# A change to a kernel

A Trainium2 kernel in Tile for eight cores. Each change is traced through the code before it is run; then its result is given, and at the end why.

## The inputs

From the reference program:

~~~python
kernel_name = 'mk_prb_d1_jaxref_r4_53ed4b'
~~~

The reference program's inputs, by name, type and shape, before any split over the cores:

~~~text
L0_attn_x: bfloat16 [4, 2048, 256]
L0_attn_w_in: bfloat16 [768, 256]
L0_attn_b_in: bfloat16 [768]
L0_attn_w_out: bfloat16 [256, 256]
L0_attn_b_out: bfloat16 [256]
L0_ffn_router_w: bfloat16 [32, 256]
L0_ffn_router_b: bfloat16 [32]
L0_ffn_weights1: bfloat16 [32, 256, 64]
L0_ffn_bias1: bfloat16 [32, 64]
L0_ffn_weights2: bfloat16 [32, 64, 256]
L0_ffn_bias2: bfloat16 [32, 256]
~~~

## The kernel

This version passes the check below.

~~~python
import numpy as np
from concourse import mybir, bass
from concourse.libnrt import get_dma_mask_from_physical, PhysicalAddress, logical_to_physical_core_id
BF = mybir.dt.bfloat16
F16 = mybir.dt.float16
F32 = mybir.dt.float32
U16 = mybir.dt.uint16
I32 = mybir.dt.int32
ET = mybir.EngineType
OP = mybir.AluOpType
AF = mybir.ActivationFunctionType
AX = mybir.AxisListType
C = 48
E = 32
NS = E * C
NT = 1024
NEG = -1.0e9
BIG = 1.0e30
ENG = dict(zip("adg", ("xev01 xev00 xev10 xev11 ohtc0 xnev00 xnev01 ohtc1 idxd0 ve0 xnev11 ye0011 ye0000 ye0111 ye0100 ye0101 qe1 ye1000 ye1001 ye1010 ye1011 ye1111 ye1110 ye1100 mte0 ve1 ote0 ote1", "xn02 z0 xn01 xn03 xn00 sl0 cs0 xn12 xn13 xn10 sl1 xnev10 cs1 qe0 idxd1 ye0010 ye0001 ye0110 ye1101 poe mte1", "ta0 tb0 ta1 tb1 z1 dd0 oht0 oht1 dd1 xn11")))
ENG = {n: k for k, v in ENG.items() for n in v.split()}
STORES = "o02 o01 o03 r02 r01 r03 o11 o12 o13 r11 r12 o00 r13 o10 r00 r10"
ORDER = """
w4 bn00 bn01 bn03 wrt xtr01 bn02 wrc xtr00 xev01 gate sum w1 ag0 sumc xtr10 bn12 std0 xtr11 w3 bn11
xev00 bn10 bn13 xev10 ta0 lg0 rstd0 ag1 pw0 tb0 xev11 tu0 pw1 xn02 ta1 pwe01 z0 lg1 w4 std1 xn01 mx0
pwe00 tu1 tb1 pwe11 oh0 pwe02 xn03 z1 rank0 xn00 pwe10 ohtr0 dd0 rm0 ohtc0 xntr00 mx1 pwe12 oht0 rk0
xntr01 w1 oh1 xnev00 q480 rank1 oht1 kd0 xnev01 cn rstd1 idx0 dd1 sl0 cm bqp ca ohtr1 vm0 xn11 i160
ohtc1 flm kd1 rep0 cs0 qm0 xn12 idxd0 rm1 ve0 xn13 g00 rk1 km0 xn10 q481 xntr11 idx1 xnev11 ovf ke0
g01 xntr10 i161 sl1 f100 xnev10 cs1 qe0 rep1 f101 rl00 idxd1 g10 icm1 f2001 rl01 idxc1 f2000 ye0011
ye0010 icm0 f2011 ye0000 idxc0 km1 g11 ye0001 ye0111 ye0110 sm0 ke1 f2010 mx03 qm1 ye0100 mx01
ye0101 f110 qe1 mx02 c0 mx00 sm1 rl10 f2100 mx13 f111 ye1000 mx11 ye1001 f2101 mx10 rl11 fn02 fn01
ye1010 out02 f2111 ye1011 out01 fn03 ye1111 X02 f2110 out03 X01 mt0 ye1110 ye1101 ye1100 X03 fn00
vm1 mte0 out00 c1 po mx12 ve1 pm0 poe mt1 w2 ex00 ex03 mte1 ex02 fn11 pm1 out11 ex01 X11 pv00 pv01
ex10 fn12 fn13 out12 ex13 pv02 pv10 pv03 out13 fn10 w1 ex11 X12 orc0 X13 onm0 ex12 pv11 pv13 out10
ot0 pv12 w1 ote0 orc1 onm1 pr0 ot1 w2 pra0 ote1 X00 pr1 pra1 X10
"""
def input_shard_spec():
    return {"L0_attn_x": (("core_a", "core_b"), "hbm", None)}
def _bf16_bits(a):
    u = np.ascontiguousarray(a, dtype=np.float32).view(np.uint32)
    return ((u + 0x7FFF + ((u >> 16) & 1)) >> 16).astype(np.uint16)
def _f16_bits(a):
    return np.ascontiguousarray(a, dtype=np.float16).view(np.uint16)
def _consts():
    p = np.arange(128)[:, None]
    q = np.arange(128)[None, :]
    one = np.ones((128, 1))
    parts = [
        ("ident", _bf16_bits(p == q), BF),
        ("tri", _bf16_bits(p < q), BF),
        ("desc", _f16_bits(one * (32 - np.arange(32))[None, :]), F16),
        ("e48", _f16_bits(one * (48 * np.arange(32))[None, :]), F16),
        ("i48", _f16_bits(one * np.arange(48)[None, :]), F16),
        ("tok", _f16_bits(p + 128 * np.arange(4)[None, :]), F16),
        ("m16", _f16_bits(p % 16 == q % 16), F16),
        ("a8", _f16_bits(p // 16 == np.arange(8)[None, :]), F16),
        ("mask", _bf16_bits(np.where(q <= p % 32, 0.0, NEG)[:, 0:32]), BF),
        ("maskT", _bf16_bits(np.where(p % 32 <= q, 0.0, NEG)[:, 0:32]), BF),
        ("qcon", _bf16_bits(np.where(p == 0, 1.0, (p < 4) & (q // 32 < p))), BF),
        ("kcon", _bf16_bits(np.where(p % 32 == 16, 1.0, np.where((p % 32 > 16) & (p % 32 < 20) & (p % 32 - 16 == q // 32), NEG, 0.0))), BF),
    ]
    off, cols = {}, []
    n = 0
    for name, a, dt in parts:
        off[name] = (n, a.shape[1], dt)
        cols.append(a)
        n += a.shape[1]
    return np.concatenate(cols, axis=1), off
def kernel(tc, ins, outs):
    nc = tc.nc
    out = outs[0]
    x = ins["L0_attn_x"]
    xv = x[:, :, :].rearrange("a n c -> (a n) c").rearrange("(s p j) c -> s p j c", p=128, j=4)
    outv = out[:, :, :].rearrange("b (s p j) c -> (b s) p j c", p=128, j=4).rearrange("(q t) p j c -> q t p j c", t=2)
    carr, coff = _consts()
    cdram = nc.inline_tensor(carr, name="consts47")
    selq = _bf16_bits(np.arange(16)[:, None] == (np.arange(16 * C)[None, :] // C))
    sdram = nc.inline_tensor(selq, name="selq47")
    crow = np.arange(512)[None, :] % 32
    qrows = nc.inline_tensor(_bf16_bits(crow == 17 + np.arange(3)[:, None]), name="qrows47")
    TT = nc.vector.tensor_tensor
    with tc.sbuf_pool(name="sb", bufs=1) as pool, tc.psum_pool(name="ps", bufs=1) as pp:
        every = [[pool.tile([128, 7, 256], BF, name=f"every{s}{j}") for j in range(4)] for s in range(2)]
        xt = pool.tile([128, 2, 4, 256], BF, name="xt")
        res = pool.tile([128, 2, 4, 256], BF, name="res")
        nA = coff["mask"][0]
        cstA = pool.tile([128, nA], U16, name="cstA")
        cstB = pool.tile([128, carr.shape[1] - nA], U16, name="cstB")
        ones = pool.tile([128, 128], BF, name="ones")
        def K(name):
            o, n, dt = coff[name]
            return (cstA[:, o:o + n] if o < nA else cstB[:, o - nA:o - nA + n]).bitcast(dt)
        def bank(dt=F32, tag="m"):
            return pp.tile([128, 512 if dt is F32 else 1024], dt, tag=tag, name=tag, bufs=1 if tag == "w" else 7)
        ident = K("ident")
        wr = pool.tile([32, 256], BF, name="wr")
        rb = pool.tile([128, 32], BF, name="rb")
        win = pool.tile([128, 6, 256], BF, name="win")
        wout = pool.tile([128, 2, 256], BF, name="wout")
        w1 = pool.tile([128, 32, 128], BF, name="w1")
        w2 = pool.tile([128, 16, 256], BF, name="w2")
        b1 = pool.tile([16, 128], BF, name="b1")
        selb = pool.tile([16, 16 * C], U16, name="selb")
        b2b = pool.tile([128, 4, 256], BF, name="b2b")
        bin_ = pool.tile([128, 768], BF, name="bin")
        bo = pool.tile([128, 256], BF, name="bo")
        gate = pool.tile([128, 128], BF, name="gate")
        epst = pool.tile([128, 1], F32, name="epst")
        dum = pool.tile([128, 1], F32, name="dum")
        xT = pool.tile([128, 2, 2, 512], BF, name="xT")
        xn = pool.tile([128, 2, 4, 256], BF, name="xn")
        S2 = range(2)
        xnT = [pool.tile([128, 512, 2], BF, name=f"xnT{s}") for s in S2]
        xs = [[pool.tile([128, NS // 2, 2], BF, name=f"xs{s}{h}") for h in S2] for s in S2]
        ys = [pool.tile([128, NS + 4, 2], BF, name=f"ys{s}") for s in S2]
        yt = [pool.tile([128, 516, 2], BF, name=f"yt{s}") for s in S2]
        h = [pool.tile([128, 16, C], BF, name=f"h{s}") for s in S2]
        idxd = [pool.tile([128, NS // 16], U16, name=f"idxd{s}") for s in S2]
        idxc = [pool.tile([128, 33], U16, name=f"idxc{s}") for s in S2]
        ohT = [pool.tile([128, 128], BF, name=f"ohT{s}") for s in S2]
        mv = [pool.tile([128, 4, 2], F32, name=f"mv{s}") for s in S2]
        lnv = [pool.tile([128, 4], F32, name=f"lnv{s}") for s in S2]
        rstd = [pool.tile([128, 4], F32, name=f"rstd{s}") for s in S2]
        std = [pool.tile([128, 4], F32, name=f"std{s}") for s in S2]
        st = [pool.tile([128, 4, 6], F32, name=f"st{s}") for s in S2]
        ta = [pool.tile([128, 4, 32], F32, name=f"ta{s}") for s in S2]
        tb = [pool.tile([128, 4, 32], F32, name=f"tb{s}") for s in S2]
        z = [pool.tile([128, 4, 32], F32, name=f"z{s}") for s in S2]
        oha = pool.tile([128, 2, 4, 32], BF, name="oha")
        oh = [oha[:, s] for s in S2]
        cnt = pool.tile([128, 8], F32, name="cnt")
        xz = [pool.tile([128, 4, 32], F32, name=f"xz{s}") for s in S2]
        oht = [pool.tile([128, 4, 32], F16, name=f"oht{s}") for s in S2]
        q48 = [pool.tile([128, 4, 48], F16, name=f"q48{s}") for s in S2]
        i16s = [pool.tile([16, NS // 16], F16, name=f"i16s{s}") for s in S2]
        cs = [pool.tile([128, 4, 8], F16, name=f"cs{s}") for s in S2]
        mx = [pool.tile([128, 4], F32, name=f"mx{s}") for s in S2]
        kd = [pool.tile([128, 4], F32, name=f"kd{s}") for s in S2]
        rk = [pool.tile([128, 2, 4], F32, name=f"rk") ][0]
        si = [pool.tile([128, 4], F32, name=f"si{s}") for s in S2]
        flag = pool.tile([128, 1], I32, name="flag")
        wrT = pool.tile([128, 2, 32], BF, name="wrT")
        sb_ = pool.tile([128, 32], F32, name="sbc")
        wq = pool.tile([128, 2, 16, 32], BF, name="wq")
        wk = pool.tile([128, 2, 16, 32], BF, name="wk")
        wv = pool.tile([128, 2, 256], BF, name="wv")
        woT = pool.tile([128, 2, 256], BF, name="woT")
        bqp = pool.tile([128, 16, 32], BF, name="bqp")
        xa0 = pool.tile([128, 2, 256], F32, name="xa0")
        qT = [pool.tile([128, 4, 128], BF, name=f"qT{s}") for s in S2]
        kT = [pool.tile([128, 4, 128], BF, name=f"kT{s}") for s in S2]
        va = [pool.tile([128, 16, 17], BF, name=f"va{s}") for s in S2]
        nm = [pool.tile([128, 4, 128], BF, name=f"nm{s}") for s in S2]
        qm = [pool.tile([128, 4, 128], BF, name=f"qm{s}") for s in S2]
        pe = [pool.tile([128, 16, 128], BF, name=f"pe{s}") for s in S2]
        rs = [pool.tile([128, 16], F32, name=f"rs{s}") for s in S2]
        ob = [pool.tile([128, 16, 16], BF, name=f"ob{s}") for s in S2]
        obT = [pool.tile([128, 2, 128], BF, name=f"obT{s}") for s in S2]
        def loads():
            w1v = w1[:].rearrange("p e (k h) -> p e k h", k=2)
            w1d_ = ins["L0_ffn_weights1"][:, :, :].rearrange("e (p k) h -> p e k h", k=2)
            w2d_ = ins["L0_ffn_weights2"][:, :, :].rearrange("(q r) h c -> (r h) q c", r=2)
            nc.sync.dma_start(out=xt[:, 0, 0:2], in_=xv[0][:, 0:2])
            nc.sync.dma_start(out=xt[:, 0, 2:4], in_=xv[0][:, 2:4])
            nc.vector.memset(bqp[:].bitcast(F32), 0.0)
            nc.vector.memset(bin_[:].bitcast(F32)[:, 256:384], 0.0)
            nc.scalar.dma_start(out=cstA[:], in_=cdram[:, 0:nA])
            nc.scalar.dma_start(out=wr[:], in_=ins["L0_ffn_router_w"][:, :])
            nc.scalar.dma_start(out=rb[:], in_=ins["L0_ffn_router_b"][:].partition_broadcast(128))
            nc.sync.dma_start(out=xt[:, 1], in_=xv[1])
            nc.sync.dma_start(out=cstB[:], in_=cdram[:, nA:])
            nc.sync.dma_start(out=bqp[1:4].bitcast(U16), in_=qrows[:, :].rearrange("r (h d) -> r h d", d=32))
            nc.sync.dma_start(out=bin_[0:1, :], in_=ins["L0_attn_b_in"][:].unsqueeze(0))
            nc.gpsimd.memset(epst[:], 1e-5)
            nc.gpsimd.memset(ones[:], 1.0)
            nc.scalar.preload_act_table_set("natural_log_exp_and_others")
            nc.scalar.dma_start(out=win[:], in_=ins["L0_attn_w_in"][:, :].rearrange("(i p) c -> p i c", p=128))
            nc.sync.dma_start(out=w1v[:, 0:16], in_=w1d_[:, 0:16])
            nc.gpsimd.dma_start(out=b1[:], in_=ins["L0_ffn_bias1"][:, :].rearrange("(q r) h -> q (r h)", r=2))
            nc.gpsimd.dma_start(out=selb[:], in_=sdram[:, :])
            nc.gpsimd.memset(bo[:].bitcast(F32), 0.0)
            nc.gpsimd.dma_start(out=bo[0:1, :], in_=ins["L0_attn_b_out"][:].unsqueeze(0))
            nc.gpsimd.memset(b2b[:].bitcast(F32), 0.0)
            nc.sync.dma_start(out=w2[:, 0:8], in_=w2d_[:, 0:8])
            nc.sync.dma_start(out=w1v[:, 16:32], in_=w1d_[:, 16:32])
            nc.sync.dma_start(out=w2[:, 8:16], in_=w2d_[:, 8:16])
            for j in range(4):
                nc.sync.dma_start(out=b2b[32 * j:32 * j + 32, j, :], in_=ins["L0_ffn_bias2"][:, :])
            nc.sync.dma_start(out=wout[:], in_=ins["L0_attn_w_out"][:, :].rearrange("(i p) c -> p i c", p=128))
        def memsets():
            f = lambda ap: nc.gpsimd.memset(ap, 0.0)
            f(wq[:].bitcast(F32)[:, :, :, 8:16])
            f(wk[:].bitcast(F32)[:, :, :, 8:16])
            for s in S2:
                nc.gpsimd.memset(idxc[s][:, 32:33], 0)
                f(nm[s][:].bitcast(F32))
                f(ys[s][:].bitcast(F32)[:, NS:NS + 4, 0])
                nc.gpsimd.memset(va[s][:, :, 16:17], 1.0)
        sh = [128, 4, 32]
        b3 = lambda a: a.unsqueeze(2).broadcast_to(sh)
        b2_ = lambda a: a.unsqueeze(1).broadcast_to(sh)
        ops = {}
        B = {}
        def V(n):
            return nc.gpsimd if ENG.get(n) == "g" else nc.vector
        def copy(n, out, in_):
            if ENG.get(n) == "d":
                nc.vector.tensor_copy(out, in_)
            else:
                nc.scalar.copy(out, in_)
        def op(name):
            def put(f):
                ops[name] = f
                return f
            return put
        def tr4(key, src):
            B[key] = bank(BF)
            for j in range(4):
                nc.tensor.transpose(B[key][:, 128 * j:128 * j + 128], src(j), ident)
        @op("wrt")
        def _():
            B["wr"] = bank(BF)
            for k in S2:
                nc.tensor.transpose(B["wr"][:, 32 * k:32 * k + 32], wr[:, k::2], ident[0:32, 0:32])
        @op("wrc")
        def _():
            nc.scalar.copy(wrT[:], B["wr"][:, 0:64].rearrange("p (k e) -> p k e", k=2))
        @op("sum")
        def _():
            B["sum"] = bank()
            for k in S2:
                nc.tensor.matmul(B["sum"][:, 0:32], lhsT=ones[:], rhs=wrT[:, k, :], start=(k == 0), stop=(k == 1))
        @op("sumc")
        def _():
            nc.scalar.copy(sb_[:], B["sum"][:, 0:32])
        def bn(s, j):
            nc.vector.bn_stats(out=st[s][:, j, :], in_=xt[:, s, j, :])
        def ag(s):
            for j in range(4):
                nc.vector.bn_aggr(out=mv[s][:, j, :], in_=st[s][:, j, :])
        def stds(s):
            nc.scalar.activation(lnv[s][:], mv[s][:, :, 1], AF.Ln, bias=epst[:])
            nc.scalar.activation(std[s][:], lnv[s][:], AF.Exp, scale=0.5)
        def r_rstd(s):
            nc.vector.reciprocal(rstd[s][:], std[s][:])
        lg = {}
        def logits(s):
            lg[s] = bank()
            for j in range(4):
                for k in S2:
                    nc.tensor.matmul(lg[s][:, 32 * j:32 * j + 32], lhsT=xT[:, k, s, 128 * j:128 * j + 128], rhs=wrT[:, k, :], start=(k == 0), stop=(k == 1))
        def r_ta(s):
            V(f"ta{s}").tensor_tensor(out=ta[s][:], in0=b2_(sb_[:]), in1=b3(mv[s][:, :, 0]), op=OP.mult)
        def r_tb(s):
            V(f"tb{s}").tensor_tensor(out=tb[s][:], in0=b2_(rb[:]), in1=b3(std[s][:]), op=OP.mult)
        def r_tu(s):
            TT(out=ta[s][:], in0=lg[s][:, 0:128].rearrange("p (j e) -> p j e", j=4), in1=ta[s][:], op=OP.subtract)
        def r_z(s):
            V(f"z{s}").tensor_tensor(out=z[s][:], in0=ta[s][:], in1=tb[s][:], op=OP.add)
        def r_mx(s):
            nc.vector.tensor_reduce(out=mx[s][:], in_=z[s][:], axis=AX.X, op=OP.max)
        def r_oh(s):
            TT(out=oh[s], in0=z[s][:], in1=b3(mx[s][:]), op=OP.is_equal)
        def r_oht(s):
            V(f"oht{s}").tensor_tensor(out=oht[s][:], in0=oh[s], in1=b3(K("tok")), op=OP.mult)
        rp = {}
        def rank_mm(s):
            rp[s] = bank()
            nc.tensor.matmul(rp[s][:, 0:128], lhsT=K("tri"), rhs=oh[s].rearrange("p j e -> p (j e)"), start=True, stop=False)
            for j in range(3):
                nc.tensor.matmul(rp[s][:, 32 * (j + 1):128], lhsT=ones[:], rhs=oh[s][:, j:j + 1, :].broadcast_to([128, 3 - j, 32]), start=False, stop=(j == 2))
        def r_rm(s):
            TT(out=xz[s][:], in0=oh[s], in1=rp[s][:, 0:128].rearrange("p (j e) -> p j e", j=4), op=OP.mult)
        def r_rk(s):
            nc.vector.tensor_reduce(out=rk[:, s, :], in_=xz[s][:], axis=AX.X, op=OP.add)
        def r_dd(s):
            V(f"dd{s}").tensor_tensor(out=ta[s][:], in0=oh[s], in1=b2_(K("e48")), op=OP.mult)
        def r_kd(s):
            nc.vector.tensor_reduce(out=kd[s][:], in_=ta[s][:], axis=AX.X, op=OP.add)
        def r_slot(s):
            V(f"sl{s}").tensor_tensor(out=si[s][:], in0=rk[:, s, :], in1=kd[s][:], op=OP.add)
        def r_q48(s):
            TT(out=q48[s][:], in0=K("i48").unsqueeze(1).broadcast_to([128, 4, 48]), in1=rk[:, s, :].unsqueeze(2).broadcast_to([128, 4, 48]), op=OP.is_equal)
        ip, p1 = {}, {}
        def idx_mm(s):
            p1[s] = bank()
            for r in range(3):
                for j in range(4):
                    nc.tensor.matmul(p1[s][0:16, 32 * r:32 * r + 32], lhsT=q48[s][:, j, 16 * r:16 * r + 16], rhs=oht[s][:, j, :], start=(j == 0), stop=(j == 3))
        def r_i16(s):
            nc.vector.tensor_scalar(out=i16s[s][:], in0=p1[s][0:16, 0:NS // 16], scalar1=511.0, scalar2=None, op0=OP.min)
        def rep_mm(s):
            ip[s] = bank()
            nc.tensor.matmul(ip[s][:, 0:NS // 16], lhsT=K("m16")[0:16, :], rhs=i16s[s][:], start=True, stop=True)
        def r_idx(s):
            copy(f"idxd{s}", idxd[s][:].rearrange("p (e r) -> p r e", r=3), ip[s][:, 0:NS // 16].rearrange("p (r e) -> p r e", r=3))
        def gather(s, hf):
            h2 = NS // 2
            nc.gpsimd.indirect_copy(xs[s][hf][:].bitcast(F32)[:, :, 0], xnT[s][:].bitcast(F32)[:, :, 0], idxd[s][:, h2 // 16 * hf:h2 // 16 * (hf + 1)], i_know_this_is_slow=True)
        def r_cs(s):
            V(f"cs{s}").tensor_tensor(out=cs[s][:], in0=K("a8").unsqueeze(1).broadcast_to([128, 4, 8]), in1=si[s][:].unsqueeze(2).broadcast_to([128, 4, 8]), op=OP.mult)
        ipc = {}
        def idxc_mm(s):
            ipc[s] = bank()
            nc.tensor.matmul(ipc[s][:, 0:32], lhsT=K("m16"), rhs=cs[s][:].rearrange("p j a -> p (j a)"), start=True, stop=True)
        def r_idxc(s):
            nc.vector.tensor_scalar(out=idxc[s][:, 0:32], in0=ipc[s][:, 0:32], scalar1=float(NS - 1), scalar2=0.0, op0=OP.min, op1=OP.max)
        def oh_tr(s):
            B["oh", s] = bank(BF)
            nc.tensor.transpose(B["oh", s][:, 0:128], oh[s].rearrange("p j e -> p (j e)"), ident)
        def oh_tc(s):
            copy(f"ohtc{s}", ohT[s][:], B["oh", s][:, 0:128])
        def r_xn(s, j):
            V(f"xn{s}{j}").tensor_scalar(out=xn[:, s, j, :], in0=xt[:, s, j, :], scalar1=mv[s][:, j, 0:1], scalar2=rstd[s][:, j:j + 1], op0=OP.subtract, op1=OP.mult)
        def f1(s, b):
            hp = B["h", s, b] = bank()
            nc.tensor.matmul(hp[:, 0:8 * C], lhsT=b1[:], rhs=selb[:, 8 * C * b:8 * C * b + 8 * C].bitcast(BF), start=True, stop=False)
            for o in range(8):
                for k in S2:
                    for par in S2:
                        e = 16 * b + 2 * o + par
                        nc.tensor.matmul(hp[64 * par:64 * par + 64, o * C:o * C + C], lhsT=w1[:, e, 64 * k:64 * k + 64], rhs=xs[s][b][:, (2 * o + par) * C:(2 * o + par) * C + C, k], start=False, stop=(o == 7 and k == 1))
        def relu(s, b):
            nc.scalar.activation(h[s][:, 8 * b:8 * b + 8, :], B["h", s, b][:, 0:8 * C].rearrange("p (a c) -> p a c", c=C), AF.Relu)
        def f2(s, b, hf):
            yp = B["y", s, b, hf] = [bank(), bank()]
            for o in range(8):
                for par in S2:
                    nc.tensor.matmul(yp[par][:, o * C:o * C + C], lhsT=w2[64 * par:64 * par + 64, 8 * b + o, 128 * hf:128 * hf + 128], rhs=h[s][64 * par:64 * par + 64, 8 * b + o, :], start=True, stop=True)
        def yev(s, b, hf, par):
            dst = ys[s][:, 0:NS, :].rearrange("p (q r c) f -> p q r c f", r=2, c=C)[:, 8 * b:8 * b + 8, par, :, hf]
            src = B["y", s, b, hf][par][:, 0:8 * C].rearrange("p (a c) -> p a c", c=C)
            copy(f"ye{s}{b}{hf}{par}", dst, src)
        def combine(s):
            nc.gpsimd.indirect_copy(yt[s][:].bitcast(F32)[:, :, 0], ys[s][:].bitcast(F32)[:, :, 0], idxc[s][:], i_know_this_is_slow=True)
        def fin(s, j):
            f = B["f", s, j] = bank()
            nc.tensor.matmul(f[:, 0:256], lhsT=ohT[s][:], rhs=b2b[:, j, :], start=True, stop=False)
            for hf in S2:
                nc.tensor.matmul(f[:, 128 * hf:128 * hf + 128], lhsT=yt[s][:, 128 * j:128 * j + 128, hf], rhs=gate[:], start=False, stop=(hf == 1))
        def out_(s, j):
            nc.vector.scalar_tensor_tensor(out=xa0[:, s, :] if j == 0 else res[:, s, j, :], in0=B["f", s, j][:, 0:256], scalar=0.0, in1=xt[:, s, j, :], op0=OP.max, op1=OP.add)
        @op("cn")
        def _():
            B["fl"] = bank()
            for j in range(4):
                nc.tensor.matmul(B["fl"][:, 0:64], lhsT=ones[:], rhs=oha[:, :, j, :], start=(j == 0), stop=(j == 3))
        @op("cm")
        def _():
            nc.vector.tensor_reduce(out=cnt[:, 0:1], in_=B["fl"][:, 0:64], axis=AX.X, op=OP.max)
        @op("ca")
        def _():
            nc.vector.tensor_reduce(out=cnt[:, 1:2], in_=B["fl"][:, 0:64], axis=AX.X, op=OP.add)
        @op("flm")
        def _():
            nc.vector.scalar_tensor_tensor(out=flag[:], in0=cnt[:, 0:1], scalar=float(C) + 0.5, in1=cnt[:, 1:2], op0=OP.is_ge, op1=OP.add)
        ohv = [pool.tile([128, 4, 32], BF, name=f"ohv{s}") for s in S2]
        nohT = [pool.tile([32, 512], BF, name=f"nohT{s}") for s in S2]
        w1d = pool.tile([128, 2, 128], BF, name="w1d")
        w2d = pool.tile([128, 256], BF, name="w2d")
        ohTd = pool.tile([128, 128], BF, name="ohTd")
        sel1 = pool.tile([16, 1], BF, name="sel1")
        sel2 = pool.tile([32, 2], BF, name="sel2")
        hd = pool.tile([128, 512], BF, name="hd")
        def overflow():
            val = nc.values_load(flag[0:1, 0:1], skip_runtime_bounds_check_because="it is only compared with zero")
            with tc.If(val > NT, preferred_fallthrough_block=True):
                nc.vector.memset(gate[:], 0.0)
                pt, hp = bank(BF), bank()
                yf = [bank(), bank()]
                for s in S2:
                    TT(out=ta[s][:], in0=z[s][:], in1=b3(mx[s][:]), op=OP.is_equal)
                    TT(out=ta[s][:], in0=ta[s][:], in1=b2_(K("desc")), op=OP.mult)
                    nc.vector.tensor_reduce(out=kd[s][:], in_=ta[s][:], axis=AX.X, op=OP.max)
                    TT(out=ohv[s][:], in0=b2_(K("desc")), in1=b3(kd[s][:]), op=OP.is_equal)
                    nc.tensor.transpose(pt[:, 0:128], ohv[s][:].rearrange("p j e -> p (j e)"), ident)
                    nc.vector.tensor_copy(ohTd[:], pt[:, 0:128])
                    nc.vector.memset(ohT[s][:], 0.0)
                    for j in range(4):
                        nc.tensor.transpose(pt[0:32, 128 * j:128 * j + 128], ohv[s][:, j, :], ident)
                    nc.vector.tensor_scalar(out=nohT[s][:], in0=pt[0:32, 0:512], scalar1=1.0, scalar2=BIG, op0=OP.subtract, op1=OP.mult)
                    for j in range(4):
                        nc.tensor.matmul(yf[j // 2][:, 256 * (j % 2):256 * (j % 2) + 256], lhsT=ohTd[:], rhs=b2b[:, j, :], start=(j % 2 == 0), stop=False)
                    with tc.For_i(0, 16, 1) as q:
                        nc.vector.tensor_copy(w1d[:], w1[:, bass.ds(2 * q, 2), :])
                        nc.vector.tensor_copy(w2d[:], w2[:, bass.ds(q, 1), :].rearrange("p a c -> p (a c)"))
                        nc.vector.tensor_copy(sel1[:], ident[0:16, bass.ds(q, 1)])
                        nc.vector.tensor_copy(sel2[:], ident[0:32, bass.ds(2 * q, 2)])
                        nc.tensor.matmul(hp[:], lhsT=b1[:], rhs=sel1[:].broadcast_to([16, 512]), start=True, stop=False)
                        for par in S2:
                            for k in S2:
                                nc.tensor.matmul(hp[64 * par:64 * par + 64, :], lhsT=w1d[:, par, 64 * k:64 * k + 64], rhs=xnT[s][:, :, k], start=False, stop=False)
                        for par in S2:
                            nc.tensor.matmul(hp[64 * par:64 * par + 64, :], lhsT=sel2[:, par:par + 1].broadcast_to([32, 64]), rhs=nohT[s][:], start=False, stop=True)
                        nc.scalar.activation(hd[:], hp[:], AF.Relu)
                        for j in range(4):
                            nc.tensor.matmul(yf[j // 2][:, 256 * (j % 2):256 * (j % 2) + 256], lhsT=hd[:, 128 * j:128 * j + 128], rhs=w2d[:], start=False, stop=False)
                    for j in range(4):
                        nc.tensor.matmul(yf[j // 2][:, 256 * (j % 2):256 * (j % 2) + 256], lhsT=gate[:], rhs=w2d[:], start=False, stop=True)
                        nc.vector.scalar_tensor_tensor(out=xt[:, s, j, :], in0=yf[j // 2][:, 256 * (j % 2):256 * (j % 2) + 256], scalar=0.0, in1=xt[:, s, j, :], op0=OP.max, op1=OP.add)
        wt = pp.tile([128, 512], F32, tag="w", name="w", bufs=1)
        def warm(n):
            for _ in range(n):
                nc.tensor.matmul(wt[:], lhsT=ones[:], rhs=ones[:].unsqueeze(1).broadcast_to([128, 4, 128]), start=True, stop=True)
        @op("bqp")
        def _():
            nc.scalar.mul(bqp[0:1, :, 0:16], bin_[0:1, 0:256].rearrange("p (h d) -> p h d", d=16), 0.25)
        def pw(k):
            pb = B["pw", k] = bank(BF)
            for i in range(6):
                nc.tensor.transpose(pb[:, 128 * i:128 * i + 128], win[:, i, k::2], ident)
        def pwe(k, i):
            src = B["pw", k][:, 256 * i:256 * i + 256]
            if i == 2:
                nc.scalar.copy(wv[:, k, :], src)
            else:
                src = src.rearrange("p (h d) -> p h d", d=16)
                if i == 0:
                    nc.scalar.mul(wq[:, k, :, 0:16], src, 0.25)
                else:
                    nc.scalar.copy(wk[:, k, :, 0:16], src)
        @op("po")
        def _():
            pb = B["po"] = bank(BF)
            for k in S2:
                for i in S2:
                    nc.tensor.transpose(pb[:, 256 * k + 128 * i:256 * k + 128 * i + 128], wout[:, i, 128 * k:128 * k + 128], ident)
        @op("poe")
        def _():
            copy("poe", woT[:], B["po"][:, 0:512].rearrange("p (k o) -> p k o", k=2))
        grp = lambda w, k, t: w[:, k, 4 * t:4 * t + 4, :].rearrange("p a b -> p (a b)")
        def q_mm(s):
            pq = B["q", s] = bank()
            for t in range(4):
                o = slice(128 * t, 128 * t + 128)
                nc.tensor.matmul(pq[:, o], lhsT=bqp[:, 4 * t:4 * t + 4, :].rearrange("p a b -> p (a b)"), rhs=K("qcon"), start=True, stop=False)
                for k in S2:
                    nc.tensor.matmul(pq[:, o], lhsT=grp(wq, k, t), rhs=xnT[s][:, 0:128, k], start=False, stop=(k == 1))
        def q_ev(s):
            copy(f"qe{s}", qT[s][:], B["q", s][:].rearrange("p (t q) -> p t q", t=4))
        def k_mm(s):
            pk = B["k", s] = bank()
            for t in range(4):
                for k in S2:
                    nc.tensor.matmul(pk[:, 128 * t:128 * t + 128], lhsT=grp(wk, k, t), rhs=xnT[s][:, 0:128, k], start=(k == 0), stop=(k == 1))
        def k_ev(s):
            TT(out=kT[s][:], in0=B["k", s][:].rearrange("p (t q) -> p t q", t=4), in1=K("kcon").unsqueeze(1).broadcast_to([128, 4, 128]), op=OP.add)
        def v_mm(s):
            pv = B["v", s] = bank()
            nc.tensor.matmul(pv[:, 0:256], lhsT=ones[:], rhs=bin_[:, 512:768], start=True, stop=False)
            for k in S2:
                nc.tensor.matmul(pv[:, 0:256], lhsT=xnT[s][:, 0:128, k], rhs=wv[:, k, :], start=False, stop=(k == 1))
        def v_ev(s):
            copy(f"ve{s}", va[s][:, :, 0:16], B["v", s][:, 0:256].rearrange("p (h d) -> p h d", d=16))
        def qk(key, s, l, r, m):
            gs = range(4)
            for g in gs:
                B[key, s, g] = bank()
            for t in range(4):
                for g in gs:
                    nc.tensor.matmul(B[key, s, g][:, 128 * t:128 * t + 128], lhsT=l[s][32 * g:32 * g + 32, t, :], rhs=r[s][32 * g:32 * g + 32, t, :], start=(t == 0), stop=False)
            for g in gs:
                for b in range(4):
                    q = slice(32 * b, 32 * b + 32)
                    nc.tensor.matmul(B[key, s, g][q, :].rearrange("p (t q) -> p t q", t=4)[:, :, q], lhsT=ident[q, q], rhs=K(m)[q, :].unsqueeze(1).broadcast_to([32, 4, 32]), start=False, stop=True, tile_position=(32 * b, 32 * b))
        def smax_mm(s):
            qk("s", s, qT, kT, "mask")
        def smax(s, g):
            nc.vector.tensor_reduce(out=nm[s][:, :, 32 * g + 16], in_=B["s", s, g][:].rearrange("p (t q) -> p t q", t=4), axis=AX.X, op=OP.max, negate=True)
        def mt_mm(s):
            B["mt", s] = bank()
            nc.tensor.matmul(B["mt", s][:], lhsT=ident, rhs=qT[s][:].rearrange("p t q -> p (t q)"), start=True, stop=False)
            for t in range(4):
                nc.tensor.matmul(B["mt", s][:, 128 * t:128 * t + 128], lhsT=nm[s][:, t, :], rhs=ident, start=False, stop=(t == 3))
        def mt_ev(s):
            copy(f"mte{s}", qm[s][:], B["mt", s][:].rearrange("p (t q) -> p t q", t=4))
        def p_mm(s):
            qk("p", s, kT, qm, "maskT")
        def p_exp(s, g):
            nc.scalar.activation(pe[s][:, 4 * g:4 * g + 4, :], B["p", s, g][:].rearrange("p (t q) -> p t q", t=4), AF.Exp)
        def pv_mm(s, g):
            if ("o", s) not in B:
                B["o", s] = bank()
            for t in range(4):
                hd_ = 4 * t + g
                nc.tensor.matmul(B["o", s][:, 17 * hd_:17 * hd_ + 17], lhsT=pe[s][:, 4 * g + t, :], rhs=va[s][:, hd_, :], start=True, stop=True)
        def o_rec(s):
            nc.vector.reciprocal(rs[s][:], B["o", s][:, 0:272].rearrange("p (h d) -> p h d", d=17)[:, :, 16])
        def o_nrm(s):
            TT(out=ob[s][:], in0=B["o", s][:, 0:272].rearrange("p (h d) -> p h d", d=17)[:, :, 0:16], in1=rs[s][:].unsqueeze(2).broadcast_to([128, 16, 16]), op=OP.mult)
        def ot_mm(s):
            pb = B["ot", s] = bank(BF)
            for k in S2:
                nc.tensor.transpose(pb[:, 128 * k:128 * k + 128], ob[s][:, 8 * k:8 * k + 8, :].rearrange("p h d -> p (h d)"), ident)
        def ot_ev(s):
            copy(f"ote{s}", obT[s][:], B["ot", s][:, 0:256].rearrange("p (k q) -> p k q", k=2))
        def pr_mm(s):
            po = B["pr", s] = bank()
            nc.tensor.matmul(po[:, 0:256], lhsT=ones[:], rhs=bo[:], start=True, stop=False)
            for k in S2:
                nc.tensor.matmul(po[:, 0:256], lhsT=obT[s][:, k, :], rhs=woT[:, k, :], start=False, stop=(k == 1))
        def pr_add(s):
            TT(out=res[:, s, 0, :], in0=B["pr", s][:, 0:256], in1=xa0[:, s, :], op=OP.add)
        first = []
        def phys(arm, rank):
            r0 = arm.logical - arm.logical % 8
            return PhysicalAddress.from_phys(logical_to_physical_core_id(r0 + rank, arm.node_id_4), node_id=arm.node_id_4)
        def send(cc, s, j):
            i = 4 * s + j
            first.append(i)
            for arm in tc.SwitchCoreId([ET.Pool], n=128):
                r = arm.logical % 8
                if r != 0:
                    tgt = phys(arm, 0)
                    mask = get_dma_mask_from_physical(arm.pa.phys, tgt.phys)
                    cc.remote_dma(every[s][j][:, r - 1, :], res[:, s, j, :], remote_sem=cc.sems[i], pid=tgt.pnc, routing_id=tgt.rid, dma_engine_mask=mask, local_sem=cc.sems[8])
                    if len(first) == 8:
                        cc.wait_inc(cc.sems[8], 8 * bin(mask).count("1"), acquire_for_writing=[res[:]], block_collective=True)
                elif len(first) == 1:
                    cc.wait_entry_barrier(synchronizes=[t[:] for e in every for t in e])
        def stores(cc):
            for arm in tc.SwitchCoreId([ET.Pool, ET.SP], n=128):
                if arm.logical % 8 != 0:
                    continue
                tot = sum(bin(get_dma_mask_from_physical(phys(arm, q).phys, arm.pa.phys)).count("1") for q in range(1, 8))
                for n in STORES.split():
                    s, j = int(n[1]), int(n[2])
                    if n[0] == "o":
                        nc.sync.dma_start(out=outv[0, s, :, j, :], in_=res[:, s, j, :])
                    else:
                        cc.wait_inc(cc.sems[4 * s + j], tot, acquire=[every[s][j][:]])
                        nc.sync.dma_start(out=outv[1:8, s, :, j, :].rearrange("q p c -> p q c"), in_=every[s][j][:])
        P = lambda f, *a: (lambda: f(*a))
        for s in S2:
            for k in S2:
                ops[f"xtr{s}{k}"] = P(tr4, ("x", s, k), lambda j, s=s, k=k: xt[:, s, j, k::2])
                ops[f"xev{s}{k}"] = lambda s=s, k=k: copy(f"xev{s}{k}", xT[:, k, s, :], B["x", s, k][:, 0:512])
                ops[f"xntr{s}{k}"] = P(tr4, ("xn", s, k), lambda j, s=s, k=k: xn[:, s, j, k::2])
                ops[f"xnev{s}{k}"] = lambda s=s, k=k: copy(f"xnev{s}{k}", xnT[s][:, :, k], B["xn", s, k][:, 0:512])
                ops[f"g{s}{k}"] = P(gather, s, k)
                ops[f"f1{s}{k}"] = P(f1, s, k)
                ops[f"rl{s}{k}"] = P(relu, s, k)
                for hf in S2:
                    ops[f"f2{s}{k}{hf}"] = P(f2, s, k, hf)
                    for par in S2:
                        ops[f"ye{s}{k}{hf}{par}"] = P(yev, s, k, hf, par)
            for j in range(4):
                ops[f"bn{s}{j}"] = P(bn, s, j)
                ops[f"xn{s}{j}"] = P(r_xn, s, j)
                ops[f"fn{s}{j}"] = P(fin, s, j)
                ops[f"out{s}{j}"] = P(out_, s, j)
                ops[f"mx{s}{j}"] = P(smax, s, j)
                ops[f"ex{s}{j}"] = P(p_exp, s, j)
                ops[f"pv{s}{j}"] = P(pv_mm, s, j)
            for n, f in dict(ag=ag, std=stds, rstd=r_rstd, lg=logits, ta=r_ta, tb=r_tb, tu=r_tu, z=r_z, mx=r_mx, oh=r_oh, dd=r_dd, kd=r_kd, sl=r_slot, oht=r_oht, rank=rank_mm, rm=r_rm, rk=r_rk, q48=r_q48, idx=idx_mm, i16=r_i16, rep=rep_mm, idxd=r_idx, cs=r_cs, icm=idxc_mm, idxc=r_idxc, ohtr=oh_tr, ohtc=oh_tc, c=combine, qm=q_mm, qe=q_ev, km=k_mm, sm=smax_mm, pm=p_mm, ke=k_ev, vm=v_mm, ve=v_ev, mt=mt_mm, mte=mt_ev, orc=o_rec, onm=o_nrm, ot=ot_mm, ote=ot_ev, pr=pr_mm, pra=pr_add).items():
                ops[f"{n}{s}"] = P(f, s)
            ops[f"pw{s}"] = P(pw, s)
            for i in range(3):
                ops[f"pwe{s}{i}"] = P(pwe, s, i)
        ops["gate"] = lambda: nc.vector.tensor_copy(gate[:], ident)
        ops["ovf"] = overflow
        for n in range(1, 9):
            ops[f"w{n}"] = P(warm, n)
        loads()
        memsets()
        with tc.collective(replica_groups=[list(range(8))], shared_outs=[t[:] for e in every for t in e], sems=9) as cc:
            for s in S2:
                for j in range(4):
                    ops[f"X{s}{j}"] = P(send, cc, s, j)
            with tc.manual_schedule(engines={ET.PE, ET.Activation, ET.DVE, ET.Pool}):
                for name in ORDER.split():
                    ops[name]()
            stores(cc)
~~~

## The check

Each version is built for the chip and then run in the instruction-level simulator with its race detector on. The run must end, and the outputs must be finite and agree with the reference within bounds. A version can fail by a data race, a semaphore race, a deadlock, NaN or inf, wrong values, a read of memory that it has not written, or a refusal by the build. The simulator fills memory that was never written with NaN and refuses most reads of bytes that still belong to an earlier tile. Tile gives a tile its slot at its first write; tiles of one tag take their slots in the order in which the code first writes them, while other ready work may be reordered; a deadlock over slots is found when the kernel is built.

## Change 1, to the kernel above

~~~diff
--- before.py
+++ after.py
@@ -352,7 +352,7 @@
             nc.vector.tensor_reduce(out=cnt[:, 1:2], in_=B["fl"][:, 0:64], axis=AX.X, op=OP.add)
         @op("flm")
         def _():
-            nc.vector.scalar_tensor_tensor(out=flag[:], in0=cnt[:, 0:1], scalar=float(C) + 0.5, in1=cnt[:, 1:2], op0=OP.is_ge, op1=OP.add)
+            nc.vector.scalar_tensor_tensor(out=flag[:], in0=cnt[:, 0:1], scalar=8.5, in1=cnt[:, 1:2], op0=OP.is_ge, op1=OP.add)
         ohv = [pool.tile([128, 4, 32], BF, name=f"ohv{s}") for s in S2]
         nohT = [pool.tile([32, 512], BF, name=f"nohT{s}") for s in S2]
         w1d = pool.tile([128, 2, 128], BF, name="w1d")
@@ -395,7 +395,8 @@
                         for j in range(4):
                             nc.tensor.matmul(yf[j // 2][:, 256 * (j % 2):256 * (j % 2) + 256], lhsT=hd[:, 128 * j:128 * j + 128], rhs=w2d[:], start=False, stop=False)
                     for j in range(4):
-                        nc.tensor.matmul(yf[j // 2][:, 256 * (j % 2):256 * (j % 2) + 256], lhsT=gate[:], rhs=w2d[:], start=False, stop=True)
+                        nc.tensor.matmul(yf[j // 2][:, 256 * (j % 2):256 * (j % 2) + 256], lhsT=gate[:], rhs=w2d[:], start=False, stop=(j % 2 == 1))
+                    for j in range(4):
                         nc.vector.scalar_tensor_tensor(out=xt[:, s, j, :], in0=yf[j // 2][:, 256 * (j % 2):256 * (j % 2) + 256], scalar=0.0, in1=xt[:, s, j, :], op0=OP.max, op1=OP.add)
         wt = pp.tile([128, 512], F32, tag="w", name="w", bufs=1)
         def warm(n):
~~~

### Trace

1. The diff, in order.
 - Hunk 1, `flm`: the `is_ge` scalar falls from `float(C) + 0.5` = 48.5 to 8.5. It touches `flag`, a [128,1] I32 tile, and reads `cnt`.
 - Hunk 2, end of `overflow`: the closing matmul has `stop=(j % 2 == 1)` in place of `stop=True`, and the four `scalar_tensor_tensor` reads move into a second j loop. It touches the two banks `yf[0]`, `yf[1]` and `xt[:, s, j, :]`. No tag, semaphore or shape changes.

2. Hunk 1 in numbers. `cn` sums `oha[:, :, j, :]` over partitions and j, giving 64 counts: 2 sequences by 32 experts. `cm` takes their maximum and `ca` their total. Each sequence has 128·4 = 512 tokens with at least one hit each, so the mean over 32 experts is at least 16 and the maximum is at least 16. Then 16 >= 8.5 gives 1, and the total is at least 1024, so `flag` is at least 1025. `tc.If(val > NT, ...)` compares with 1024. The branch is therefore entered for any inputs; the old threshold needed an expert with 49 or more tokens.

3. Hunk 2, the accumulation. Per bank, j=0 of the bias matmul has `start=True`, clearing bits over the whole 2 KiB bank; j=1 has `start=False` and overwrites columns 256:512, whose bits are clear. The q loop adds for 16 trips into both halves. Closing matmuls: j=0 stop False, j=1 stop True, j=2 False, j=3 True, after which the reads begin. Does the False on even j spoil columns 0:256? The Trainium skill's PSUM page says `last_mm` behaves as 0x0, so no value depends on it, and both halves are complete before any read. The product is `gate`, zeroed at the branch's top, times finite `w2d`, so it adds 0. This closes.

4. Hunk 2, bank conflict. In one bank the PE writes for j=0 and j=1 now both precede the DVE reads; Tile orders PE against DVE on the same bank. For s=1, the bias matmul rewrites `yf` after the s=0 reads, ordered the same way. No new conflict appears.

5. Since the branch now runs, each of its reads of a tile that it does not first write itself needs a writer ahead of `ovf`. `z1`, `mx1`, `oh1` stand earlier in `ORDER`; `ohtc1` comes before `flm`, so the `ohT[s]` memset lands after the copy. `w1`, `w2`, `b1`, `b2b` are written in `loads()`. `xt` is overwritten here, and its normalising readers `xn00` to `xn13` all stand before `ovf`; `xn10` is the last of them.

6. `xnT`: the branch has `rhs=xnT[s][:, :, k]` for s in 0,1 and k in 0,1. The writer is `copy(f"xnev{s}{k}", xnT[s][:, :, k], ...)`. The order ends `xntr11 idx1 xnev11 ovf ke0`, then `g01 xntr10 i161 sl1 f100 xnev10`. Before `ovf` stand `xnev00`, `xnev01` and `xnev11`. Where is `xnev10`? Six names after `ovf`, with its source transpose `xntr10` also after it.

7. Could the copy still be hoisted ahead? `xnev10` runs on DVE and `xntr10` on PE, both inside `tc.manual_schedule` over these engines. The code's read comes first, so the dependency recorded is a write after a read, making the copy follow the branch. No other line writes `xnT[1][:, :, 0]`; no memset covers it.

8. Trips by hand. s=0: both halves are written, and q=0, q=7, q=15 read real data. s=1, q=0: the `hp` matmul starts with `b1`; par=0, k=0 then streams `xnT[1][:, :, 0]`, 512 columns of bf16 at stride 2 over 128 partitions. Those bytes were never written. The fill is NaN, which would go on into `hp`. Under the old threshold the branch, where skipped, never issued this read.

9. Is there an earlier infinity? `nohT` is (0−1)·1e30 or 0, finite in bf16 and fp32; adding it to `hp` gives a large negative number that Relu takes to 0. `hd`, `w1d` and `w2d` are all written before use. Nothing fails earlier on s=0.

10. Weighing. Hunk 2 holds up. Hunk 1 makes the branch certain, and within it the s=1 pass meets a certain read of the unwritten half of `xnT[1]`, on every schedule that keeps the written order. NaN is its consequence and comes after that read. The forecast is a read of never-written memory.

Verdict before the run: it reads memory that it has not written, or goes out of bounds (chance of passing: 6 in 100).

### Result

The version read memory that it had not written, or went out of bounds.

~~~text
concourse.bass_interp.WorkerFailure: Worker process crashed during simulation: 1 (exit code 1), 2 (exit code 1), 3 (exit code 1), 4 (exit code 1), 5 (exit code 1), 6 (exit code 1), 7 (exit code 1), 8 (exit code 1)
Worker 1 raised RuntimeError: Attempt to read data for sbuf tensor xnT1_130 (id: 35) accessed memory that's uninitialized
(The other workers' errors are in this exception's `raised`, and on stderr.)
~~~

## Trying a fix

Steps 6 to 8 found it: `xnT1_130` is the tile named `xnT1`, whose plane 0 only `xnev10` writes, behind `ovf`. All eight workers crashed; Worker 1's error names this tile. The repair must place that write first; moving `ovf` behind `xnev10` keeps both hunks.

~~~diff
--- before.py
+++ after.py
@@ -25,6 +25,6 @@
 pwe00 tu1 tb1 pwe11 oh0 pwe02 xn03 z1 rank0 xn00 pwe10 ohtr0 dd0 rm0 ohtc0 xntr00 mx1 pwe12 oht0 rk0
 xntr01 w1 oh1 xnev00 q480 rank1 oht1 kd0 xnev01 cn rstd1 idx0 dd1 sl0 cm bqp ca ohtr1 vm0 xn11 i160
-ohtc1 flm kd1 rep0 cs0 qm0 xn12 idxd0 rm1 ve0 xn13 g00 rk1 km0 xn10 q481 xntr11 idx1 xnev11 ovf ke0
-g01 xntr10 i161 sl1 f100 xnev10 cs1 qe0 rep1 f101 rl00 idxd1 g10 icm1 f2001 rl01 idxc1 f2000 ye0011
+ohtc1 flm kd1 rep0 cs0 qm0 xn12 idxd0 rm1 ve0 xn13 g00 rk1 km0 xn10 q481 xntr11 idx1 xnev11 ke0
+g01 xntr10 i161 sl1 f100 xnev10 ovf cs1 qe0 rep1 f101 rl00 idxd1 g10 icm1 f2001 rl01 idxc1 f2000 ye0011
 ye0010 icm0 f2011 ye0000 idxc0 km1 g11 ye0001 ye0111 ye0110 sm0 ke1 f2010 mx03 qm1 ye0100 mx01
 ye0101 f110 qe1 mx02 c0 mx00 sm1 rl10 f2100 mx13 f111 ye1000 mx11 ye1001 f2101 mx10 rl11 fn02 fn01
~~~

All four `xnev` copies now precede the branch. Across it only the banks of `qm0` and `f100` stay live, so its four banks make 6 of 7. `sl1` reads `kd[1]` before the branch overwrites it, and every `out_` still follows. The remaining risk is the rest of the branch, whose dynamic loop and s=1 pass have not been seen to finish; its arithmetic agrees with the main path on paper. Chance of passing: 85 in 100.

The patched version passed the check.

The pass confirms that the missing write was the fault and that the branch, now taken for any inputs, finishes with accepted values; the patched version was not run on a chip. The patch cures the fault. It also moves `ke0`, `g01`, `i161`, `sl1` and `f100` ahead of the branch, which this fault did not require. By the code, moving just `xntr10` and `xnev10` ahead of `ovf` would also place the write first. No run tested hunk 2 alone.

## Why change 1 failed

The deciding rule, that a read needs an earlier write, comes from the check. Before the change the branch was skipped unless an expert exceeded 48 tokens or a tied token raised the total past 1024, so the order did no harm to inputs that skipped it. The change made the branch, and with it this read, certain. A chip would be harmed too (not run): the matmul would take whatever SBUF held, and the code carries that into `xt[:, 1]`.

The trace in hindsight. The forecast was right. Step 6 decided it; step 2's arithmetic made the branch certain, and step 7 excluded another writer. One count is false: step 6 puts `xnev10` "Six names after `ovf`", but six names stand between the two and `xnev10` is the seventh; the conclusion does not depend on it. Step 2's last clause is true of the comparison alone, since a tied token would also lift the total, and with it `flag`, past 1024. Step 5's claim about the normalising readers of `xt` is true; `out00` to `out13` also read `xt`, after the branch, by design. The result settles that the copy was not hoisted ahead of the branch and that the read is refused before any NaN is reported. Hunk 2 drew no complaint before the failure, and the patched version passes with both hunks kept.

To carry over. When a change makes a rarely taken branch certain, list every tile and half the branch reads and find each writer's place in the issue order before the branch.
